# A change to a kernel

A Trainium2 kernel in raw Bass. Each change is traced through the code before it is run; then its result is given, and at the end why.

## The inputs

From the reference program:

~~~python
kernel_name = 'mk_adaln_ffn_d1_seqx_r4_66b874'
~~~

The reference program's inputs, by name, type and shape:

~~~text
x: float32 [4, 512, 512]
cond_2048: float32 [4, 512]
L0_cond_W_emb: float32 [512, 1024]
L0_cond_b_emb: float32 [1024]
L0_cond_g_norm: float32 [512]
L0_cond_W_qkv: float32 [512, 1536]
L0_cond_g_q: float32 [32]
L0_cond_g_k: float32 [32]
L0_cond_W_out: float32 [512, 512]
L0_ffn_ln1_w: float32 [512]
L0_ffn_ln2_w: float32 [512]
L0_ffn_kv_d_w: float32 [512, 128]
L0_ffn_q_d_w: float32 [512, 128]
L0_ffn_k_u_w: float32 [128, 256]
L0_ffn_v_u_w: float32 [128, 512]
L0_ffn_q_u_w: float32 [128, 256]
L0_ffn_rope_k_w: float32 [512, 256]
L0_ffn_rope_q_w: float32 [128, 256]
L0_ffn_o_w: float32 [512, 512]
L0_ffn_sh_gate: float32 [512, 256]
L0_ffn_sh_up: float32 [512, 256]
L0_ffn_sh_down: float32 [256, 512]
L0_ffn_r_gate: float32 [7, 512, 256]
L0_ffn_r_up: float32 [7, 512, 256]
L0_ffn_r_down: float32 [7, 256, 512]
L0_ffn_router_w: float32 [512, 7]
L0_ffn_router_b: float32 [7]
~~~

## The kernel

This version passes the check below. Parts that the changes do not touch are left out, as marked.

~~~python
from contextlib import ExitStack
import math
import numpy as np
import concourse.bass as bass
from concourse import mybir
# ... lines 6 to 11 stand in the diff
P = 128
B, S, D = 4, 512, 512
NT, NC = S // P, D // P
H, DH = 16, 32
RD = DH // 2
LAT = 128
INNER = 256
NE, NR = 8, 7
NI = INNER // P
HPG, NG = P // DH, H * DH // P
SCALE = float(DH) ** -0.5
SCALING = 8.0
EPS_COND, EPS_FFN = 1e-6, 1e-5
NEG = -1e30
MAGIC = 0x5F3759DF
XSTACK = 3 * DH
NSTK = 8
VW = DH + 1
NPR = H // 2
HALF = P // 2
OW = HALF + VW
STEPS_P = 2 * NT
NB = 2 * B
STEPS_H = H * NT
NSTEPS = NB * STEPS_H
# ... lines 37 to 39 left out
GROUP = 4
NX = 2 * GROUP
def phase(k):
    return 1 if k < B else 2
# ... lines 44 to 54 left out
def beside_heads(k):
    i, j, after, at = k - 1, k + 1, k + 2, {}
# ... lines 57 to 62 left out
    if i >= 0:
        put((5,), [("back", i, NPR - 1)])
        put((8,), [("turn_o", i, NC - 1)])
        put((23, 27, 31, 35) if phase(j) == 1 else (25, 29, 33, 37), each("out", i, NT))
        if phase(i) == 2:
# ... lines 68 to 77 left out
    if j < NB and phase(j) == 1:
# ... lines 79 to 93 left out
    if after < NB:
        square, norm, scale = normalize(after)
        if phase(j) == 1:
# ... lines 97 to 121 left out
def head_step(M):
    k, m = divmod(M, STEPS_H)
    p, n = divmod(m, STEPS_P)
    return k, 2 * p + n % 2, n // 2
# ... lines 126 to 137 left out
for M_ in range(NSTEPS):
    IN_ORDER += [("max", max_turn(M_))] if max_turn(M_) else []
    IN_ORDER += BESIDE[M_ // STEPS_H].get(M_ % STEPS_H, [])
# ... lines 141 to 148 left out
NROUTED = (2 * B * S - NR) // P + NR
# ... lines 150 to 157 left out
PAY = 3
SMALL_AT, TILES_AT, TILES_SIZE = 1152, 8160, 24576
WEIGHTS_AT, SBUF_END = TILES_AT + TILES_SIZE, 229344
class Ring:
    def __init__(self, name, sem, banks, no=None):
# ... lines 163 to 167 left out
    def bank(self, m):
        return self.banks[self.item(m) % self.n]
# ... lines 170 to 176 left out
    def wait_read(self, eng, m):
        m = self.item(m)
        eng.wait_ge(self.free[m % self.n], m // self.n + 1)
    def filled(self, ins, m):
        ins.then_inc(self.full[self.item(m) % self.n], 1)
    def cleared(self, ins, m):
        ins.then_inc(self.free[self.item(m) % self.n], 1)
def build(nc, x_d, cond_d, wemb_d, bemb_d, gnorm_d, wqkv_d, gq_d, gk_d, wout_d, ln1_d, ln2_d, kvd_d,
          qd_d, ku_d, vu_d, qu_d, rk_d, rq_d, ow_d, gate_d, up_d, down_d, rw_d, rb_d, cos_d, sin_d,
          out_d):
    dram = lambda name, shape: nc.dram_tensor(name, shape, F32, kind="Internal").ap()
    x1_s = dram("x1_s", (B, P, NT, D))
    acc_s = dram("acc_s", (B * S + SPARE, D))
    acc2_s = dram("acc2_s", (B * S + SPARE, D))
    x2_s = dram("x2_s", (B * S + SPARE, D))
    by_batch = lambda t: t[0:B * S].rearrange("(b t p) n -> b p t n", t=NT, p=P)
    split_s = dram("split_s", (NG, P, 4, S))
    with ExitStack() as ctx:
        sem = lambda name: ctx.enter_context(nc.semaphore(name))
        psum = ctx.enter_context(nc.psum_tensor("psum", [P, 8, 512], F32))
        at = lambda name, where, shape, dt=F32: nc.alloc_sbuf_tensor_at(name, shape, dt, offset=where)
        class Strip:
            def __init__(self, where):
                self.where = where
            def __call__(self, name, shape, dt=F32):
                t = at(name, self.where, shape, dt)
# ... lines 203 to 214 stand in the diff
        sst2, rst2 = small("sst2", [P, NT]), small("rst2", [P, 2, NT])
        rsh = small("rsh", [P, 2, NT * 2 * H])
        nmax, rden = small("nmax", [P, 2, 2 * NT]), small("rden", [P, 2, NT, 2])
        rwh, rwl = small("rwh", [P, NC, NE], F32R), small("rwl", [P, NC, NE], F32R)
        rb = small("rb", [P, NE])
        row_of = small("row_of_slot", [P, NROUTED], I32)
        w_of = small("weight_of_slot", [P, NROUTED])
        expert_of = small("expert_of_tile", [P, NROUTED], I32)
        assert small.where <= TILES_AT
        heads_ = Strip(TILES_AT)
        qk = heads_("qk", [P, NT, 2 * D])
        xt = heads_("xt", [P, NT, D])
        assert heads_.where == TILES_AT + TILES_SIZE
        tiles = Strip(TILES_AT)
        xg = tiles("tile_rows", [P, 2, D])
        xth, xtl = tiles("tile_x_hi", [P, 2, NC, P], F32R), tiles("tile_x_lo", [P, 2, NC, P], F32R)
        hth, htl = tiles("tile_h_hi", [P, 2, NI, P], F32R), tiles("tile_h_lo", [P, 2, NI, P], F32R)
        sg, hv = tiles("tile_gate", [P, 2, INNER]), tiles("tile_h", [P, 2, INNER])
        yb = tiles("tile_y", [P, 2, D])
        assert tiles.where == TILES_AT + TILES_SIZE
        first = Strip(WEIGHTS_AT)
# ... lines 236 to 242 left out
        kqh, kql = second("kq_hi", [P, 2, S], F32R), second("kq_lo", [P, 2, S], F32R)
# ... lines 244 to 250 left out
        split = rest("split", [P, 4, S], F32R)
        probs = rest("probs", [P, NX, S])
        vals = [rest(f"vals{n}", [P, NT, H, VW]) for n in range(2)]
        vs = rest("vs", [P, 2, S])
        stack = rest("stack", [P, 2, NSTK, S], F32R)
        oh, ol = rest("o_hi", [P, NC, S], F32R), rest("o_lo", [P, NC, S], F32R)
        oc = rest("o_chunk", [P, 2, NT, P])
        ev = rest("o_pair", [P, 2, S])
        mrow = rest("max_rows", [P, P], F32R)
        yt = rest("yt", [P, NT, D])
        xh, xl = rest("xh", [P, NC, S], F32R), rest("xl", [P, NC, S], F32R)
        junk = rest("junk", [P, S])
# ... lines 263 to 266 left out
        wemb = at("w_emb", rest.where - 4 * (2 * NT * RD + NT * 2 * H + S + 2 * NC * S), [P, NC, 2 * D])
# ... lines 268 to 274 left out
        assert rest.where <= last_.where <= SBUF_END
        work = Strip(last_.where - ew_size * 2 * NR)
        onehot = at("row_onehot", work.where, [P, 2, NT, P], F32R)
        passed = at("tile_ends_passed", work.where, [P, NROUTED, NR - 1])
        top = work("top", [P, 2, B * NT, NE])
        tied = work("router_ties", [P, B * NT, NE])
        counts = [work(f"counts{i}", [P, 8 + B * NT, NE]) for i in range(3)]
        work.where = last_.where - ew_size * 2 * NR + 4 * 2 * NT * P
        load = work("tile_payload", [P, 2, NT, PAY, NROUTED], F32R)
        payload = work("payload", [P, 2, B * NT, PAY])
        spare1 = work("spare_plus_1", [P, 1])
        best, low = work("best", [P, 2, B * NT]), work("lowest", [P, B * NT])
        wsum, wtop = work("wsum", [P, 2, B * NT]), work("wtop", [P, 2, B * NT])
        count_i, tiles_i = work("count_int", [P, NE], I32), work("tiles_int", [P, NE], I32)
        ends = [work(f"tile_ends{i}", [P, 8 + NE]) for i in range(3)]
        slot = work("slot", [P, 2, B * NT])
        slot_i, part_i = work("slot_int", [P, 2, B * NT], I32), work("part_int", [P, 2, 2, B * NT], I32)
        part = work("part", [P, 2, 2, B * NT])
        ones = work("ones", [P, P])
        upto, tok1 = work("upto", [P, P]), work("token_plus_1", [P, B * NT])
        ef, rf, rtmp = work("expert_f", [P, NROUTED]), work("row_f", [P, NROUTED]), work("row_tmp", [P, NROUTED])
        assert work.where <= last_.where - ew_size * (2 * NR - 1)
        final = Strip(WEIGHTS_AT)
        sum2, sum1 = final("second_sums", [P, B, NT, D]), final("first_sums", [P, B, NT, D])
        v_ld, v2_ld = sem("vectors_loaded"), sem("small_tables_loaded")
        c_ok, r_ok, m_ok = sem("constants_ready"), sem("rounded_constants_ready"), sem("vals_and_stack_set")
        ones_ok = sem("ones_set")
        step = sem("dve_steps")
        vT, wemb_ld, mod_mm = sem("vectors_turned"), sem("w_emb_loaded"), sem("modulation_product")
        rw_ok, rw_hi, rw_lo = (sem(f"router_weights_{x}") for x in ("scaled", "hi", "lo"))
        spare_set = sem("spare_rows_set")
        w1_ld = [sem(f"w1_loaded{c}") for c in range(2)]
        w1_hi, w1_lo = sem("w1_hi_ready"), sem("w1_lo_ready")
        o1_ld, o1_id, o1_hi, o1_lo = (sem(f"wout_{x}") for x in ("loaded", "plus_identity", "hi_ready", "lo_ready"))
        w2_ld, w2_sc, w2_hi, w2_lo = (sem(f"w2_{x}") for x in ("loaded", "scaled", "hi_ready", "lo_ready"))
        o2_ld, o2_hi, o2_lo = (sem(f"wo_{x}") for x in ("loaded", "hi_ready", "lo_ready"))
        x_ld, x_sq, x_n = sem("x_loaded"), sem("x_squares"), sem("x_normalized")
        h_sq, h_n = sem("h_squares"), sem("h_normalized")
        hi_ok = sem("hi_of_psum")
        v_ok, v_hi, v_lo = sem("value_ready"), sem("value_hi"), sem("value_lo")
        qk_ok = sem("qk_copied")
        hsq, hsum = sem("head_squares"), sem("head_square_sums")
        h_sc = sem("heads_scaled")
        rot_in, rot, rot_add = sem("rotary_inputs"), sem("rotary_terms"), sem("rotary_added")
        k_st, q_st = sem("split_k_stored"), sem("split_q_stored")
        stack_ld, rows_ld = [sem(f"stack_loaded{i}") for i in range(4)], [sem(f"max_rows_loaded{i}") for i in range(2)]
        pv_mm = sem("pv_products")
        y1_st = sem("x1_stored")
        r_ld, acc_ok, acc_st, x2_st = sem("residuals_loaded"), sem("acc_ready"), sem("acc_stored"), sem("x2_rows_stored")
        lg_ok = sem("logits_ready")
        ring = Ring("ring", sem, (0, 1), RING_NO)
        sq = Ring("scores", sem, (2, 3, 6))
        sk = Ring("scoresT", sem, (4, 5))
        o = Ring("pv", sem, (7,))
        es_ld, es_hi, es_lo = (sem(f"shared_{x}") for x in ("loaded", "hi", "lo"))
        er_ld = [sem(f"expert{e}_loaded") for e in range(NR)]
        er_hi, er_lo, er_lo2 = (sem(f"expert_{x}") for x in ("hi", "lo_by_pool", "lo_by_dve"))
        xg_ld, y_st = ([sem(f"tile_{x}{i}") for i in range(2)] for x in ("rows_loaded", "stored"))
        xg_got, y_added = ([sem(f"tile_{x}{i}") for i in range(2)] for x in ("rows_gathered", "added"))
        t_mm, x_hi, x_lo = (sem(f"tile_{x}") for x in ("turned", "x_hi", "x_lo"))
        g_mm, g_silu, h_v = (sem(f"tile_{x}") for x in ("gate_up", "silu", "h"))
        h_mm, h_hi, h_lo = (sem(f"tile_{x}") for x in ("h_turned", "h_hi", "h_lo"))
        y_mm, y_out = sem("tile_down"), sem("tile_y")
        g_exp, g_step, g_mm_r = sem("router_exp"), sem("router_steps"), sem("router_products")
        routed, out_st = sem("slots_ready"), sem("output_stored")
        experts_known = sem("expert_of_tile_ready")
        sum2_ld, sum_ld = sem("second_sums_loaded"), [sem(f"sums_loaded{b}") for b in range(B)]
        summed = sem("sums_added")
        XB, GB, HB, YB = (4, 5), (2, 3), 6, 7
        X2_SLOT, ROUTER_SLOT, CHOOSE_SLOT, COUNT_SLOT, READ_SLOT = 1, 2, 3, 5, 12
        STEP_CONST, STEP_FIRST, STEP_COUNTED, STEP_PLACED, STEP_SLOTS, STEP_CHUNK = 11, 20, 30, 42, 48, 3
        HI_EARLY = {0: ((1, 0), (1, 1)), 1: ((3, 0),), 2: ((3, 1),), 3: ((3, 2),), 4: ((2, 0),), 5: ((2, 2),), 6: ((4, 1),),
                    7: ((5, 0),), 8: ((5, 2),), 9: ((6, 1),), 13: ((0, 1),)}
        HI_LATE = {0: ((1, 2),), 4: ((2, 1),), 5: ((4, 0),), 6: ((4, 2),), 7: ((5, 1),), 8: ((6, 0),), 9: ((6, 2),),
                   12: ((0, 0),), 13: ((0, 2),)}
        TABLE_MID, TABLE_LATE = {8: (0,), 9: (2,), 10: (3,), 11: (5,), 12: (6, 7)}, {8: (1,), 10: (4,)}
        CHUNKS = 2 * B
        side = psum[:, 0, :]
        hit = side[:, 0:NT * NROUTED].rearrange("p (j n) -> p j n", n=NROUTED)
        upto_p = side[:, 160:160 + P]
        prob = side[:, 288:288 + B * NT * NE].rearrange("p (j e) -> p j e", e=NE)
        slot_e = side[:, 288:288 + B * NT * NE].rearrange("p (j e) -> p j e", e=NE)
        def step_chunk(n):
            return STEP_SLOTS + (n + 1) * STEP_CHUNK
        CONSTANTS, MEMORY = 9, 4
        def before(key, kind):
            return sum(x[0] == kind for x in IN_ORDER[:IN_ORDER.index(key)])
        W2_D, W2_KU, W2_Q, W2_VU = 0, 2048, 2304, 2816
        W2_CUT = [(n * 512, 512) for n in range(6)] + [(3072, 256)]
        def wait_stack(eng, p):
            eng.wait_ge(stack_ld[p % 4], 96 * (p // 4 + (1 if p % 4 else 2)))
        FIRST_PARTS, FIRST_SIDE = {"k": {0: 2, 1: 2, 2: 3}, "q": {0: 0, 1: 1, 2: 0}}, {"k": 1, "q": 0}
        block = ctx.enter_context(nc.Block())
        @block.sync
        def _(sp):
            def split_no(j, g):
                return NG * j + g + 1
            def store_k(j, g):
                ring.wait_read(sp, ("turn", j, g, "k"))
                if j:
                    for a in range(2):
                        wait_stack(sp, NPR * (j - 1) + 2 * g + a)
                sp.dma_start(split_s[g][:, 2:4], split[:, 2:4, :].bitcast(F32)).then_inc(k_st, 16)
            def store_q(j, g):
                if j < B:
                    sp.wait_ge(v_lo, VALUE_NO["turn", j, g, "q"] + 1)
                else:
                    ring.wait_read(sp, ("turn", j, g, "q"))
                sp.dma_start(split_s[g][:, 0:2], split[:, 0:2, :].bitcast(F32)).then_inc(q_st, 16)
            def load_pair(k, q):
                p = NPR * k + q
                if p >= 4:
                    sk.wait_full(sp, STEPS_P * (p - 4) + STEPS_P - 1)
# ... lines 388 to 448 left out
            sp.wait_ge(c_ok, CONSTANTS)
            for t_ in (acc_s, acc2_s, x2_s):
                sp.dma_start(t_[B * S:, :], oh[:, 0, :].bitcast(F32)).then_inc(spare_set, 16)
# ... lines 452 to 461 left out
            for k in range(NB):
                i, j = k - 1, k + 1
                for m in range(STEPS_H):
                    if max_turn(k * STEPS_H + m) is not None:
                        place_rows(max_turn(k * STEPS_H + m))
# ... lines 467 to 476 left out
                    if i >= 0 and phase(i) == 1 and m == 46:
                        store_x1(i)
                    if i >= 0 and phase(i) == 2 and m == 46:
                        store_acc(i)
                    if i >= 0 and phase(i) == 2 and m == 54:
# ... lines 482 to 517 left out
            sk.wait_full(sp, NSTEPS - 1)
# ... lines 519 to 559 left out
        def _(pe):
            def three(out, lhs, rhs, ready=None):
                n = len(lhs)
                for i, ((ah, al), (bh, bl)) in enumerate(zip(lhs, rhs)):
# ... lines 564 to 567 left out
                    last = nc.tensor.matmul(out, ah, bl, start=False, stop=(i == n - 1))
                return last
            def turn(key, src):
                ring.wait_free(pe, key)
                for t in range(NT):
                    last = nc.tensor.transpose(psum[:, ring.bank(key), t * P:(t + 1) * P], src(t), ident[:, :])
                ring.filled(last, key)
            def product(key, lhs, rhs, ready=None):
                ring.wait_free(pe, key)
                n = rhs[0][0].shape[-1]
                ring.filled(three(psum[:, ring.bank(key), 0:n], lhs, rhs, ready), key)
# ... lines 579 to 595 left out
            def beside(key):
# ... lines 597 to 610 left out
                elif kind == "qk":
# ... lines 612 to 621 left out
                    else:
                        ring.wait_free(pe, key)
                        three(psum[:, ring.bank(key), 0:256], [latent(0, t)], [w2(W2_KU, 256)])
                        ring.filled(three(psum[:, ring.bank(key), 256:512], tokens(t), w2d(256, 256)), key)
# ... lines 626 to 639 left out
                elif kind == "back":
# ... lines 641 to 643 left out
                    for t in range(NT):
                        last = nc.tensor.transpose(psum[:, ring.bank(key), t * P:t * P + OW],
                                                   ev[0:OW, p % 2, t * P:(t + 1) * P], ident[0:OW, 0:OW])
                    ring.filled(last, key)
# ... lines 648 to 668 left out
                elif kind == "upto":
                    pe.wait_ge(ones_ok, 1)
                    ring.wait_free(pe, key)
                    bank = ring.bank(key)
                    nc.tensor.matmul(psum[:, bank, 0:P], ones[:, :], below[:, :], start=True, stop=True)
                    ring.filled(nc.tensor.matmul(psum[:, bank, P:P + 1], below[:, :], ones[:, 0:1], start=True, stop=True), key)
                elif kind == "router":
                    if at_[0] == 0:
# ... lines 677 to 681 left out
                        last = three(psum[0:NE, ring.bank(key), :], [(rwh[:, c, :], rwl[:, c, :]) for c in range(NC)], chans())
                    else:
                        ring.wait_read(pe, ("router", j, 0))
                        ring.wait_free(pe, key)
                        for t in range(NT):
                            last = nc.tensor.transpose(psum[:, ring.bank(key), t * NE:(t + 1) * NE],
                                                       junk[0:NE, t * P:(t + 1) * P], ident[0:NE, 0:NE])
                    ring.filled(last, key)
            def scores(M):
                k, h, t = head_step(M)
                if M % STEPS_P == 0:
                    wait_stack(pe, M // STEPS_P)
                sq.wait_free(pe, M)
                n = (t + 1) * P if phase(k) == 2 else S
                st = stack[0:XSTACK, :, h % NSTK]
                sq.filled(nc.tensor.matmul(psum[:, sq.bank(M), 0:n], st[:, 0, t * P:(t + 1) * P], st[:, 1, 0:n],
                                           start=True, stop=True), M)
            def turn_max(p):
                key = ("max", p)
                ring.wait_free(pe, key)
                for m in (STEPS_P - 2, STEPS_P - 1):
                    sq.wait_read(pe, STEPS_P * p + m)
                ring.filled(nc.tensor.transpose(psum[0:2 * NT, ring.bank(key), 0:P], nmax[:, p % 2, :], ident[:, :]), key)
            def scores_t(M):
                k, h, t = head_step(M)
                if M % STEPS_P == 0:
                    p = M // STEPS_P
                    pe.wait_ge(rows_ld[p % 2], 16 * (p // 2 + 1))
                sk.wait_free(pe, M)
                masked = phase(k) == 2
                lo = t * P if masked else 0
                bank = sk.bank(M)
                st = stack[0:XSTACK + 1, :, h % NSTK]
# ... lines 715 to 721 stand in the diff
                p, side = M // STEPS_P, h % 2 * HALF
                if M % STEPS_P == 0:
                    o.wait_free(pe, p)
                if M % STEPS_H == 0:
                    for n in (NT - 2, NT - 1):
                        ring.wait_read(pe, ("v", k, n))
                sk.wait_read(pe, M)
                lo = t * P if phase(k) == 2 else 0
                nc.tensor.matmul(psum[side:side + VW, o.bank(p), lo:S], vals[k % 2][:, t, h, :], probs[:, M % NX, lo:S],
                                 start=(t == 0), stop=(t == NT - 1)).then_inc(pv_mm, 1)
            pe.wait_ge(c_ok, CONSTANTS)
            pe.wait_ge(v_ld, 6 * 16)
            nc.tensor.transpose(psum[:, 2, 0:34], vrow[0:34, :], ident[0:34, 0:34]).then_inc(vT, 1)
            pe.wait_ge(step, 1)
            pe.wait_ge(wemb_ld, 32)
            for m in range(2 * NC):
                for c in range(NC):
                    last = nc.tensor.matmul(psum[:, 3, m * B:(m + 1) * B], wemb[:, c, m * P:(m + 1) * P],
                                            vcol[:, c:16:4], start=(c == 0), stop=(c == NC - 1))
            last.then_inc(mod_mm, 1)
            for key in FIRST:
                if key in RING_NO:
                    beside(key)
            pe.wait_ge(r_ok, 2)
            pe.wait_ge(m_ok, MEMORY)
            for M in range(LEAD):
                scores(M)
                if M == STEPS_P + 1:
                    turn_max(0)
            for M in range(NSTEPS + LAG):
                if M + LEAD < NSTEPS:
                    scores(M + LEAD)
                if M < NSTEPS:
                    if max_turn(M) is not None:
                        turn_max(max_turn(M))
                    scores_t(M)
                if (M - LAG) % GROUP == GROUP - 1 and M > LAG:
                    for n in range(GROUP):
                        pv(M - LAG - GROUP + 1 + n)
                if M < NSTEPS:
                    for key in BESIDE[M // STEPS_H].get(M % STEPS_H, ()):
                        if key in RING_NO:
                            beside(key)
            def tile_turn(i):
                if i in ROUTED:
                    pe.wait_ge(xg_got[i % 2], 16 * (ROUTED.index(i) // 2 + 1))
                else:
                    pe.wait_ge(xg_ld[i % 2], 16 * (i // 2 + 1))
                if i >= 2:
                    pe.wait_ge(x_lo, i - 1)
                else:
                    sk.wait_read(pe, NSTEPS - 2 + i)
                for c in range(NC):
                    last = nc.tensor.transpose(psum[:, XB[i % 2], c * P:(c + 1) * P], xg[:, i % 2, c * P:(c + 1) * P],
                                               ident[:, :])
                last.then_inc(t_mm, 1)
# ... lines 778 to 782 left out
            def gate_up(i, half):
# ... lines 784 to 800 left out
                for c in (2 * half, 2 * half + 1):
# ... lines 802 to 804 left out
                    last = nc.tensor.matmul(out, xth[:, q, c, :], weight(i, 1, c), start=False, stop=(c == NC - 1))
                if half == 1:
                    last.then_inc(g_mm, 1)
            def turn_h(i):
# ... lines 809 to 814 left out
                for n in range(NI):
                    last = nc.tensor.transpose(psum[:, HB, (q * NI + n) * P:(q * NI + n + 1) * P],
                                               hv[:, q, n * P:(n + 1) * P], ident[:, :])
                last.then_inc(h_mm, 1)
            def down(i):
# ... lines 820 to 825 left out
                for n in range(NI):
# ... lines 827 to 829 left out
                    last = nc.tensor.matmul(out, hth[:, q, n, :], weight(i, 1, NC + n), start=False, stop=(n == NI - 1))
                last.then_inc(y_mm, 1)
# ... lines 832 to 838 left out
            def table_product(n):
                pe.wait_ge(g_step, step_chunk(n))
                for j in range(NT):
                    last = nc.tensor.matmul(psum[:, 1, 0:PAY * NROUTED], onehot[:, n % 2, j, :],
                                            load[:, n % 2, j].rearrange("p a n -> p (a n)"),
                                            start=(n == 0 and j == 0), stop=(n == CHUNKS - 1 and j == NT - 1))
                last.then_inc(g_mm_r, 1)
# ... lines 846 to 879 left out
        def _(act):
            def copy(out, src):
                return nc.scalar.activation(out, src, ACT.Copy)
            def bank_of(key):
                ring.wait_full(act, key)
                return psum[:, ring.bank(key), :]
            def hi_of(key, out):
                copy(out, bank_of(key)).then_inc(hi_ok, 1)
            def hi_of_value(key, out):
                n = VALUE_NO[key]
                act.wait_ge(v_ok, n + 1)
                copy(out, vs[:, n % 2, :]).then_inc(v_hi, 1)
            def beside(key):
# ... lines 893 to 925 left out
                elif kind == "qk":
                    n, = at_
                    t, c = divmod(n, 2)
                    if j < B:
                        ring.cleared(copy(qk[:, t, c * D:(c + 1) * D], bank_of(key)), key)
                    else:
                        bank = bank_of(key)
                        copy(qk[:, t, c * D:(c + 1) * D].rearrange("p (h d) -> p h d", d=DH)[:, :, 0:RD],
                             bank[:, 0:H * RD].rearrange("p (h d) -> p h d", d=RD)).then_inc(qk_ok, 1)
# ... lines 935 to 937 left out
                        ring.cleared(copy(rp[:, c, :], bank[:, H * RD:]), key)
                elif kind == "v":
                    t, = at_
                    if j >= 2:
                        act.wait_ge(pv_mm, STEPS_H * (j - 1))
                    ring.cleared(copy(vals[j % 2][:, t, :, 0:DH], bank_of(key).rearrange("p (h d) -> p h d", d=DH)), key)
# ... lines 944 to 964 left out
            def max_rows(p):
                key = ("max", p)
                ring.cleared(copy(mrow[DH * (p % 2):DH * (p % 2) + 2 * NT, :], bank_of(key)[0:2 * NT, 0:P]), key)
            def pair_out(p):
                act.wait_ge(pv_mm, STEPS_P * (p + 1))
                if p >= 2:
                    ring.wait_full(act, ("back", *divmod(p - 2, NPR)))
                o.cleared(copy(ev[0:OW, p % 2, :], psum[0:OW, o.bank(p), :]), p)
            def weights(key):
                kind, n = key
                if kind == "wo1":
                    act.wait_ge(o1_id, n + 1)
                    copy(o1h[:, n, :], o1_raw[:, n, :]).then_inc(o1_hi, 1)
                elif kind == "w2":
                    at_, width = W2_CUT[n]
                    if n < NC:
                        act.wait_ge(w2_sc, n + 1)
                    else:
                        act.wait_ge(w2_ld, 7 * 16)
                    copy(w2h[:, at_:at_ + width], w2_raw[:, at_:at_ + width]).then_inc(w2_hi, 1)
                elif kind == "wo2":
                    act.wait_ge(o2_ld, 32)
                    copy(o2h[:, n, :], o2_raw[:, n, :]).then_inc(o2_hi, 1)
                else:
                    act.wait_ge(es_ld, 48)
                    copy(esh[:, n, :], es_raw[:, n, :]).then_inc(es_hi, 1)
            act.wait_ge(vT, 1)
# ... lines 992 to 998 stand in the diff
                act.wait_ge(w1_ld[c // 2], 32)
                copy(w1h[:, c, :], w1_raw[:, c, :]).then_inc(w1_hi, 1)
            for key in FIRST[NT:]:
                beside(key)
                if key == ("turn", 0, 0, "k"):
                    ring.wait_read(act, key)
                    place_first("k")
                    act.wait_ge(v_lo, VALUE_NO["turn", 0, 0, "q"] + 1)
                    place_first("q")
                if key == ("v", 0, 0):
                    act.wait_ge(rw_ok, 1)
                    copy(rwh[:, :, :], rwt[:, :, :]).then_inc(rw_hi, 1)
            max_rows(0)
            ring.wait_read(act, ("max", 0))
            act.dma_start(stack[XSTACK:XSTACK + 1, 0, 0:2, :].bitcast(F32).rearrange("a h (t c) -> a (h t) c", c=P),
                          mrow[0:2 * NT, :].bitcast(F32)).then_inc(rows_ld[0], 16)
            for M in range(NSTEPS):
                k, m = divmod(M, STEPS_H)
                sk.wait_full(act, M)
                if M >= NX:
                    act.wait_ge(pv_mm, M - NX + 1)
                lo = head_step(M)[2] * P if phase(k) == 2 else 0
                sk.cleared(nc.scalar.activation(probs[:, M % NX, lo:S], psum[:, sk.bank(M), lo:S], ACT.Exp, scale=SCALE), M)
# ... lines 1022 to 1069 left out
                beside(("square2", LAST, t))
            for s in range(NTILES):
                hi_of_h(s)
                if s + 2 < NTILES:
                    hi_of_x(s + 2)
                if s == X2_SLOT:
                    beside(("x2", LAST, 0))
                    beside(("x2", LAST, 1))
                if s + 1 < NTILES:
                    silu(s + 1)
                if s == X2_SLOT:
                    beside(("x2", LAST, 2))
                    beside(("x2", LAST, 3))
                for e, c in HI_EARLY.get(s, ()):
                    split_expert(e, c)
                if s < NSHARED:
                    shared_out(s)
                if s == CHOOSE_SLOT - 1:
                    act.wait_ge(lg_ok, B)
                    nc.scalar.activation(tied[:, :, :], logits[:, :, :], ACT.Exp, scale=-1.0).then_inc(g_exp, 1)
                for e, c in HI_LATE.get(s, ()):
                    split_expert(e, c)
        @block.gpsimd
        def _(pool):
            nc.gpsimd.memset(ident[:, :], 0.0).then_inc(c_ok, 1)
            nc.gpsimd.memset(vs[:, :, 0:P], 0.0).then_inc(c_ok, 1)
            nc.gpsimd.memset(causal[:, :], 0.0).then_inc(c_ok, 1)
            nc.gpsimd.memset(below[:, :], 1.0).then_inc(c_ok, 1)
            pool.wait_ge(c_ok, 4)
            nc.gpsimd.affine_select(out=ident[:, :], in_=ident[:, :], compare_op=ALU.not_equal, fill=1.0, base=0,
                                    pattern=[[-1, P]], channel_multiplier=1).then_inc(c_ok, 1)
            nc.gpsimd.affine_select(out=vs[:, 0, 0:P], in_=vs[:, 0, 0:P], compare_op=ALU.is_ge, fill=NEG, base=0,
                                    pattern=[[1, P]], channel_multiplier=-1).then_inc(c_ok, 1)
            nc.gpsimd.affine_select(out=causal[:, S - P:], in_=causal[:, S - P:], compare_op=ALU.is_ge, fill=NEG, base=0,
                                    pattern=[[-1, P]], channel_multiplier=1).then_inc(c_ok, 1)
            nc.gpsimd.affine_select(out=below[:, :], in_=below[:, :], compare_op=ALU.is_ge, fill=0.0, base=-1,
                                    pattern=[[1, P]], channel_multiplier=-1).then_inc(c_ok, 1)
            nc.gpsimd.memset(oh[:, 0, :].bitcast(F32), 0.0).then_inc(c_ok, 1)
            pool.wait_ge(c_ok, CONSTANTS)
            def lo_of_value(key, hi, out):
                n = VALUE_NO[key]
                pool.wait_ge(v_hi, n + 1)
                nc.gpsimd.tensor_tensor(out, vs[:, n % 2, :], hi.bitcast(F32), ALU.subtract).then_inc(v_lo, 1)
            def beside(key):
                kind, j, *at_ = key
                if kind == "x" and j < B:
                    c, = at_
                    lo_of_value(key, xh[:, c, :], xl[:, c, :])
                elif kind == "turn" and j < B and at_[1] == "q":
                    lo_of_value(key, split[:, 0, :], split[:, 1, :])
                elif kind == "qk" and j < B:
                    n, = at_
                    t, c = divmod(n, 2)
                    ring.wait_read(pool, key)
                    n += 2 * NT * j
                    if n >= 2:
                        pool.wait_ge(hsum, n - 1)
# ... lines 1127 to 1129 left out
                    nc.gpsimd.tensor_tensor(vs[:, n % 2, :], src, src, ALU.mult).then_inc(hsq, 1)
                elif kind == "rope":
# ... lines 1132 to 1135 left out
                    r = lambda a: vs[:, n % 2, a * 256:(a + 1) * 256].rearrange("p (h d) -> p h d", d=RD)
# ... lines 1137 to 1146 left out
                kind, n = key
                if kind == "wo1":
                    pool.wait_ge(o1_hi, n + 1)
                    nc.gpsimd.tensor_tensor(o1l[:, n, :], o1_raw[:, n, :], o1h[:, n, :].bitcast(F32),
                                            ALU.subtract).then_inc(o1_lo, 1)
                elif kind == "w2":
                    at_, width = W2_CUT[n]
                    pool.wait_ge(w2_hi, n + 1)
                    nc.gpsimd.tensor_tensor(w2l[:, at_:at_ + width], w2_raw[:, at_:at_ + width],
                                            w2h[:, at_:at_ + width].bitcast(F32), ALU.subtract).then_inc(w2_lo, 1)
                elif kind == "wo2":
                    pool.wait_ge(o2_hi, n + 1)
                    nc.gpsimd.tensor_tensor(o2l[:, n, :], o2_raw[:, n, :], o2h[:, n, :].bitcast(F32),
                                            ALU.subtract).then_inc(o2_lo, 1)
                else:
                    pool.wait_ge(es_hi, n + 1)
                    nc.gpsimd.tensor_tensor(esl[:, n, :], es_raw[:, n, :], esh[:, n, :].bitcast(F32),
                                            ALU.subtract).then_inc(es_lo, 1)
            for key in FIRST:
                beside(key)
            pool.wait_ge(o1_ld, 16)
            for n in range(NC):
                d = o1_raw[:, n, n * P:(n + 1) * P]
                nc.gpsimd.tensor_tensor(d, d, ident[:, :], ALU.add).then_inc(o1_id, 1)
            for k in range(NB):
                for m in range(STEPS_H):
                    for key in BESIDE[k].get(m, ()):
                        if key[0] in ("wo1", "w2", "wo2", "ws"):
                            weights(key)
                        else:
                            beside(key)
            for t in range(NT):
                beside(("out", LAST, t))
            def split_expert(e, c):
                pool.wait_ge(er_hi, 3 * EXPERT_ORDER.index(e) + c + 1)
                nc.gpsimd.tensor_tensor(erl[:, e, 2 * c:2 * c + 2, :], ew_raw[e][:, 2 * c:2 * c + 2, :],
                                        erh[:, e, 2 * c:2 * c + 2, :].bitcast(F32), ALU.subtract).then_inc(er_lo, 1)
            def gather(i):
                r = ROUTED.index(i)
                pool.wait_ge(t_mm, i - 1)
                nc.gpsimd.indirect_dma_start(xg[:, i % 2, :], None, x2_s[:, :],
                                             bass.IndirectOffsetOnAxis(ap=row_of[:, r:r + 1], axis=0))\
                    .then_inc(xg_got[i % 2], 16)
            def scatter(i):
                r = ROUTED.index(i)
                pool.wait_ge(y_out, i + 1)
                if r == 0:
                    for q in range(2):
                        pool.wait_ge(y_st[q], 16 * (NSHARED // 2))
                if r >= 2:
# ... lines 1197 to 1223 left out
        def _(dve):
# ... lines 1225 to 1247 left out
            def lo_of(key, hi, out):
                dve.wait_ge(hi_ok, HI_NO[key] + 1)
                ring.cleared(V.tensor_tensor(out, psum[:, ring.bank(key), :], hi.bitcast(F32), ALU.subtract), key)
            def value(key, s1, s2):
# ... lines 1252 to 1255 left out
                src = psum[:, ring.bank(key), :]
                if s2 is None:
                    V.tensor_scalar(vs[:, n % 2, :], src, s1, None, ALU.mult).then_inc(v_ok, 1)
                else:
                    V.tensor_scalar(vs[:, n % 2, :], src, s1, s2, ALU.mult, ALU.add).then_inc(v_ok, 1)
                dve.wait_ge(v_ok, n + 1)
                dve.sem_inc(ring.free[RING_NO[key] % 2], 1)
            def beside(key):
# ... lines 1264 to 1284 left out
                elif kind == "hsum":
# ... lines 1286 to 1289 left out
                    V.tensor_reduce(ssh[:, t, c * H:(c + 1) * H], vs[:, n % 2, :].rearrange("p (h d) -> p h d", d=DH),
# ... lines 1291 to 1302 left out
                elif kind == "rope":
# ... lines 1304 to 1312 left out
                    t1 = vs[:, n % 2, 0:256].rearrange("p (h d) -> p h d", d=RD)
                    t2 = vs[:, n % 2, 256:512].rearrange("p (h d) -> p h d", d=RD)
# ... lines 1315 to 1329 left out
                elif kind == "back":
                    p, = at_
                    ring.wait_full(dve, key)
                    src = psum[:, ring.bank(key), :].rearrange("p (t a d) -> p t a d", a=2, d=HALF)
# ... lines 1334 to 1338 left out
                elif kind == "out":
                    t, = at_
                    ring.wait_full(dve, key)
                    if j < B:
                        if t == 0:
                            dve.wait_ge(y1_st, 16 * j)
                        ring.cleared(V.tensor_copy(yt[:, t, :], psum[:, ring.bank(key), :]), key)
                    else:
                        if t == 0:
                            dve.wait_ge(r_ld, 32 * (j - B + 1))
                        ring.cleared(V.tensor_tensor(res[:, t, :], psum[:, ring.bank(key), :], res[:, t, :], ALU.add), key)
# ... lines 1350 to 1362 left out
                elif kind == "upto":
                    ring.wait_full(dve, key)
                    bank = ring.bank(key)
                    glink(V.tensor_copy(upto[:, :], psum[:, bank, 0:P]))
                    glink(V.tensor_scalar(tok1[:, :], upto[:, 0:B * NT], float(P), 1.0, ALU.mult, ALU.add))
                    glink(V.tensor_scalar(spare1[:, :], psum[:, bank, P:P + 1], float(B * S + 1), None, ALU.add))
                    glink(V.tensor_tensor(tok1[:, :], tok1[:, :], psum[:, bank, P:P + 1].broadcast_to([P, B * NT]), ALU.add))
# ... lines 1370 to 1377 left out
                elif kind == "router":
                    ring.wait_full(dve, key)
                    if at_[0] == 0:
                        ring.cleared(V.tensor_copy(junk[0:NE, :], psum[0:NE, ring.bank(key), :]), key)
                    else:
                        V.tensor_tensor(logits[:, (j - B) * NT:(j - B + 1) * NT, :],
                                        psum[:, ring.bank(key), 0:NT * NE].rearrange("p (t e) -> p t e", e=NE),
# ... lines 1385 to 1387 left out
            def maximum(M):
                k, h, t = head_step(M)
# ... lines 1390 to 1392 left out
                if phase(k) == 1:
                    sq.cleared(V.tensor_reduce(out, psum[:, sq.bank(M), :], AX.X, ALU.max, negate=True), M)
                else:
                    x = psum[:, sq.bank(M), 0:(t + 1) * P]
                    sq.cleared(V.tensor_tensor_reduce(out=x, in0=x, in1=causal[:, (NT - 1 - t) * P:], scale=-1.0, scalar=-NEG,
                                                      op0=ALU.add, op1=ALU.min, accum_out=out), M)
            for n in range(2):
                V.memset(vals[n][:, :, :, :], 1.0).then_inc(m_ok, 1)
            V.memset(stack[XSTACK:XSTACK + 1, 1, :, :].bitcast(F32), 1.0).then_inc(m_ok, 1)
            V.memset(psum[DH:HALF, o.banks[0], :], 0.0).then_inc(m_ok, 1)
            dve.wait_ge(vT, 1)
            link(V.tensor_copy(vcol[:, 0:34], psum[:, 2, 0:34]))
            link(V.tensor_tensor(gqk[:, :], vcol[:, 32:33], vcol[:, 33:34], ALU.mult))
            link(V.memset(rwt[:, :, NR:NE], 0.0))
            link(V.memset(rb[:, NR:NE], 0.0))
            for key in FIRST[NT:3 * NT]:
                beside(key)
            for c in range(NC):
                dve.wait_ge(w1_hi, c + 1)
                V.tensor_tensor(w1l[:, c, :], w1_raw[:, c, :], w1h[:, c, :].bitcast(F32), ALU.subtract).then_inc(w1_lo, 1)
            dve.wait_ge(mod_mm, 1)
            link(V.tensor_tensor(modall[:, :, :], psum[:, 3, 0:2 * NC * B].rearrange("p (m b) -> p b m", b=B),
                                 vcol[:, 16:16 + 2 * NC].unsqueeze(1).broadcast_to([P, B, 2 * NC]), ALU.add))
            link(V.scalar_tensor_tensor(out=modall[:, :, 0:NC], in0=modall[:, :, 0:NC], scalar=1.0,
                                        in1=vcol[:, 24:24 + NC].unsqueeze(1).broadcast_to([P, B, NC]),
                                        op0=ALU.add, op1=ALU.mult))
            dve.wait_ge(r_ok, 2)
            for key in FIRST[3 * NT:]:
                beside(key)
                if key == ("hnorm", 0, 3):
                    dve.wait_ge(v2_ld, 64)
                    dve.sem_inc(rw_ok, 1)
                if key == ("turn", 0, 0, "k"):
                    dve.wait_ge(rw_hi, 1)
                    V.tensor_tensor(rwl[:, :, :], rwt[:, :, :], rwh[:, :, :].bitcast(F32), ALU.subtract).then_inc(rw_lo, 1)
            for M in range(LEAD):
                maximum(M)
            for M in range(NSTEPS):
                if M + LEAD < NSTEPS:
                    maximum(M + LEAD)
                if M < NSTEPS:
                    k, m = divmod(M, STEPS_H)
                    for key in BESIDE[k].get(m, ()):
                        if key[0] == "w2":
                            n = key[1]
                            if n < NC:
                                dve.wait_ge(w2_ld, 7 * 16)
                                w = w2_raw[:, n * 512:(n + 1) * 512]
                                V.tensor_scalar(w, w, vcol[:, 28 + n:29 + n], None, ALU.mult).then_inc(w2_sc, 1)
                        elif key[0] not in ("wo1", "wo2", "ws"):
                            beside(key)
# ... lines 1444 to 1550 left out
            def find_experts():
                glink(V.tensor_tensor(passed[:, :, :], upto_p[:, 0:NROUTED].unsqueeze(2).broadcast_to([P, NROUTED, NR - 1]),
                                      ends[1][:, 8:8 + NR - 1].unsqueeze(1).broadcast_to([P, NROUTED, NR - 1]), ALU.is_ge))
# ... lines 1554 to 1640 left out
def rope_tables():
    half = RD // 2
    freq = (1.0 / np.float32(10000.0) ** (np.arange(0, RD, 2, dtype=np.float32) / np.float32(RD))).astype(np.float32)
    ang = np.outer(np.arange(S, dtype=np.float32), freq).astype(np.float32)
    cos, sin = np.cos(ang), np.sin(ang)
    return (np.concatenate([cos, cos], 1).astype(np.float32), np.concatenate([-sin, sin], 1).astype(np.float32))
def kernel(**inputs):
# ... lines 1648 to 1661 left out
    args.append(nc.dram_tensor("out_dram", (B, S, D), F32, kind="ExternalOutput").ap())
# ... lines 1663 to 1665 left out
~~~

## The check

Each version is built for the chip and then run in the instruction-level simulator with its race detector on. The run must end, and the outputs must be finite and agree with the reference within bounds. A version can fail by a data race, a semaphore race, a deadlock, NaN or inf, wrong values, a read of memory that it has not written, or a refusal by the build. The simulator fills memory that was never written with NaN and refuses most reads of bytes that still belong to an earlier tile.

## Change 1, to the kernel above

~~~diff
--- before.py
+++ after.py
@@ -6,6 +6,7 @@
 F32 = mybir.dt.float32
 F32R = mybir.dt.float32r
 I32 = mybir.dt.int32
+BF16 = mybir.dt.bfloat16
 ALU = mybir.AluOpType
 ACT = mybir.ActivationFunctionType
 AX = mybir.AxisListType
@@ -203,12 +204,12 @@
                 self.where += -(-math.prod(shape[1:]) * 4 // 32) * 32
                 return t
         small = Strip(SMALL_AT)
-        ident, identr = small("ident", [P, P]), small("identr", [P, P], F32R)
+        ident, identb = small("ident", [P, P]), small("ident_bf16", [P, P], BF16)
         below = small("below", [P, P])
         causal = small("causal", [P, S])
         vcol = small("vcol", [P, 38])
         logits = small("logits", [P, B * NT, NE])
-        mask = small("mask", [P, P], F32R)
+        mask = small("mask", [P, P], BF16)
         modall = small("modall", [P, B, 2 * NC])
         gqk = small("gqk", [P, 1])
         sst, rst = small("sst", [P, NT]), small("rst", [P, 2, NT])
@@ -715,7 +716,7 @@
                 last = nc.tensor.matmul(psum[:, bank, lo:S], st[:, 1, t * P:(t + 1) * P], st[:, 0, lo:S],
                                         start=True, stop=not masked)
                 if masked:
-                    last = nc.tensor.matmul(psum[:, bank, lo:lo + P], identr[:, :], mask[:, :], start=False, stop=True)
+                    last = nc.tensor.matmul(psum[:, bank, lo:lo + P], identb[:, :], mask[:, :], start=False, stop=True)
                 sk.filled(last, M)
             def pv(M):
                 k, h, t = head_step(M)
@@ -992,7 +993,7 @@
             for t in range(NT):
                 beside(FIRST[t])
             act.wait_ge(c_ok, CONSTANTS)
-            copy(identr[:, :], ident[:, :]).then_inc(r_ok, 1)
+            copy(identb[:, :], ident[:, :]).then_inc(r_ok, 1)
             copy(mask[:, :], vs[:, 0, 0:P]).then_inc(r_ok, 1)
             act.wait_ge(m_ok, MEMORY)
             for c in range(NC):
~~~

### Trace

1. The hunks, in order.
   - Header: adds the name `BF16 = mybir.dt.bfloat16`.
   - Strip `small`: `identr` [P, P] F32R becomes `identb`, named "ident_bf16", [P, P] BF16; `mask` [P, P] goes from F32R to BF16.
   - PE, `scores_t`: the masked second matmul takes `identb` and `mask`, into the bank of ring `sk` (4 or 5), columns `lo:lo + P`.
   - ACT prologue: `copy(identr...)` becomes `copy(identb[:, :], ident[:, :])`, still incrementing `r_ok`. The copy into `mask` is textually the same but now writes bf16.

2. Space. `Strip.__call__` advances by `-(-math.prod(shape[1:]) * 4 // 32) * 32`, with 4 bytes whatever the dtype. For [P, P] that is 512 bytes; a bf16 tile uses 256 of them. Every later offset in `small` is unchanged, so `assert small.where <= TILES_AT` holds as before. Starts remain multiples of 32, so the 2-byte alignment of a bf16 operand holds. No overlap arises, since the tiles only shrink.

3. Names. Does any left-out line still read `identr`? The printed uses of the old name are the allocation, the matmul and the copy, and all three change. The diff shows no other use; the left-out parts are described as untouched. The transposes printed use `ident`, which stays F32. Nothing printed leaves a dangling name.

4. Who writes the new bytes before the first read? ACT runs `act.wait_ge(c_ok, CONSTANTS)` with CONSTANTS = 9: four memsets, four affine_selects and the `oh` memset make 9. So `ident` and `vs[:, 0, 0:P]` are complete. Both copies then increment `r_ok` to 2. PE waits `pe.wait_ge(r_ok, 2)` before the LEAD loop, hence before any `scores_t`. The waits and counts are untouched. DVE also has `dve.wait_ge(r_ok, 2)` before later writes to `vs`. Order closed.

5. Values in bf16. `ident` holds 0.0 and 1.0, exact in bf16. `vs[:, 0, 0:P]` holds 0.0 where the affine value `c - p >= 0`, else NEG = -1e30. bf16 has fp32's exponent range, so -1e30 stays finite, off by less than 0.4 percent. The product is 1.0 * -1e30 plus 127 terms of 0 * (0 or -1e30), which are zero or -0.0; no inf * 0 occurs. Accumulation is fp32 in PSUM. The masked score is about -1e30, and with `scale=SCALE` = 32 ** -0.5, Exp receives about -1.8e29 and gives 0. The unmasked entries receive exactly 0. Results therefore equal the old ones.

6. Is a bf16 matmul legal in an accumulation group opened by an F32R one? The first matmul is `st[:, 1, t * P:(t + 1) * P], st[:, 0, lo:S]`, both F32R, `start=True, stop=not masked`; the second has `start=False, stop=True`. The operand dtypes belong to each instruction; the PSUM output is fp32 in both. Per the Trainium skill's PSUM page, a matmul without `first_mm` adds where the bit is set, and the first matmul set bits over `lo:S`, which contains `lo:lo + P`. At t = 0, lo = 0 and columns 0:128; at t = 3, lo = 384 and 384:512, the last columns. Both operands of the second matmul are bf16, so no mix of 4-byte and 2-byte operands inside one instruction exists. K = 128 partitions, M = 128, N = 128: within limits.

7. Does the builder object to low precision? ScalarE writes bf16 to SBUF, and the skill's engine page says its activation takes bf16 or fp32. The narrow-write rule concerns PSUM; these outputs are in SBUF. The copy is a plain activation with no accumulator output, so there is no low-precision accumulation. The matmul's bf16 operands are ordinary TensorE input. The skill does not say that a builder switch is required for bf16; F32R already needs rounded producers, and a bf16 producer is a converting write.

8. Does the changed dtype move the weight load? A bf16 stationary operand uses a separate LDWEIGHTS, whereas the F32R matmul loads its own. The skill says LDWEIGHTS may be pulled ahead of in-flight matmuls, but matmuls themselves stay in program order, so the group order holds. `identb` is never rewritten in printed lines, so an early load reads final bytes. `sk.filled(last, M)` attaches its increment to the second matmul, so ACT waits for both.

9. Partition split: the first matmul contracts over `XSTACK + 1` = 97 partitions, the second over 128. Both start at partition 0 and write the same bank and all 128 partitions, so there is no row-tile clash at different starts.

10. Weighing: the riskiest new access is the bf16 `mask` read added onto an F32R group. It closes on `pe.wait_ge(r_ok, 2)` for order and on the exponent range of bf16 for value. No fault is found, so the forecast is a pass, with a small residue for an unseen builder check.

Verdict before the run: it passes the check (chance of passing: 93 in 100).

### Result

The version passed the check. It also gave the right result on a Trainium2 chip.

## Why change 1 passed

A near version produced NaN or inf:

~~~text
NonfiniteError: dt.float32@psum_set+2048:[[4096, 128], [1, 512]]_acted has 317 nonfinite elements, 0.48370361328125%
~~~

From that version to this one (the hunks that bear on the fault; 8 others are left out):

~~~diff
--- before.py
+++ after.py
@@ -708,8 +710,13 @@
                     pe.wait_ge(rows_ld[p % 2], 16 * (p // 2 + 1))
                 sk.wait_free(pe, M)
-                lo = t * P if phase(k) == 2 else 0
+                masked = phase(k) == 2
+                lo = t * P if masked else 0
+                bank = sk.bank(M)
                 st = stack[0:XSTACK + 1, :, h % NSTK]
-                sk.filled(nc.tensor.matmul(psum[:, sk.bank(M), lo:S], st[:, 1, t * P:(t + 1) * P], st[:, 0, lo:S],
-                                           start=True, stop=True), M)
+                last = nc.tensor.matmul(psum[:, bank, lo:S], st[:, 1, t * P:(t + 1) * P], st[:, 0, lo:S],
+                                        start=True, stop=not masked)
+                if masked:
+                    last = nc.tensor.matmul(psum[:, bank, lo:lo + P], identb[:, :], mask[:, :], start=False, stop=True)
+                sk.filled(last, M)
             def pv(M):
                 k, h, t = head_step(M)
@@ -988,4 +994,6 @@
                 beside(FIRST[t])
             act.wait_ge(c_ok, CONSTANTS)
+            copy(identb[:, :], ident[:, :]).then_inc(r_ok, 1)
+            copy(mask[:, :], vs[:, 0, 0:P]).then_inc(r_ok, 1)
             act.wait_ge(m_ok, MEMORY)
             for c in range(NC):
@@ -1086,9 +1094,12 @@
         def _(pool):
             nc.gpsimd.memset(ident[:, :], 0.0).then_inc(c_ok, 1)
+            nc.gpsimd.memset(vs[:, :, 0:P], 0.0).then_inc(c_ok, 1)
             nc.gpsimd.memset(causal[:, :], 0.0).then_inc(c_ok, 1)
             nc.gpsimd.memset(below[:, :], 1.0).then_inc(c_ok, 1)
-            pool.wait_ge(c_ok, 3)
+            pool.wait_ge(c_ok, 4)
             nc.gpsimd.affine_select(out=ident[:, :], in_=ident[:, :], compare_op=ALU.not_equal, fill=1.0, base=0,
                                     pattern=[[-1, P]], channel_multiplier=1).then_inc(c_ok, 1)
+            nc.gpsimd.affine_select(out=vs[:, 0, 0:P], in_=vs[:, 0, 0:P], compare_op=ALU.is_ge, fill=NEG, base=0,
+                                    pattern=[[1, P]], channel_multiplier=-1).then_inc(c_ok, 1)
             nc.gpsimd.affine_select(out=causal[:, S - P:], in_=causal[:, S - P:], compare_op=ALU.is_ge, fill=NEG, base=0,
                                     pattern=[[-1, P]], channel_multiplier=1).then_inc(c_ok, 1)
@@ -1159,14 +1170,6 @@
                 d = o1_raw[:, n, n * P:(n + 1) * P]
                 nc.gpsimd.tensor_tensor(d, d, ident[:, :], ALU.add).then_inc(o1_id, 1)
-            def cut_ahead(M):
-                k, h, t = head_step(M)
-                sk.wait_read(pool, M)
-                x = probs[:, M % NX, t * P:(t + 1) * P]
-                nc.gpsimd.affine_select(out=x, in_=x, compare_op=ALU.is_ge, fill=0.0, base=0, pattern=[[1, P]],
-                                        channel_multiplier=-1).then_inc(cut, 1)
             for k in range(NB):
                 for m in range(STEPS_H):
-                    if phase(k) == 2:
-                        cut_ahead(k * STEPS_H + m)
                     for key in BESIDE[k].get(m, ()):
                         if key[0] in ("wo1", "w2", "wo2", "ws"):
~~~

The place most easily broken is Exp overflow on masked entries. In phase 2 the row maximum covers causal keys only: `in1=causal[:, (NT - 1 - t) * P:]` feeds `nmax`, which reaches `scores_t` through the extra stack row. A later key can score far above that maximum. `nc.tensor.matmul(psum[:, bank, lo:lo + P], identb[:, :], mask[:, :], start=False, stop=True)` adds about -1e30 before Exp, so Exp gives 0. bf16 keeps 0 and 1 exact and -1e30 finite; the value only has to be hugely negative.

The near version had no such matmul. It ran Exp on the raw scores and zeroed the future keys afterwards with `cut_ahead`, too late for the check on the activation itself.

The message fits: 317 of 128 × 512 = 65536 elements is 0.4837 percent. A row stride of 4096 matches 8 × 512 floats; if the offset 2048 is counted in elements too, it is bank 4, an `sk` bank. Likely this is a phase 2 step with t = 0, where `lo` is 0. The message names neither the step nor the instruction. The overflow rule comes from the code; the stop at a nonfinite activation comes from the message.

The trace in hindsight. The forecast was right. Step 5 decided it: finite -1e30 in bf16, no inf times 0, Exp gives 0; 1e30 × 32 ** -0.5 is about 1.8e29, as written. Step 4 recounts to 9 increments on `c_ok` and 2 on `r_ok`; step 9 to 97 partitions; step 2 to 512 and 256 bytes. Step 3 rested on left-out lines for other uses of `identr`, and step 4 in part for writers of `vs`. Step 7's "F32R already needs rounded producers" was a guess. The result settles the open doubts on builder acceptance and on a bf16 matmul joining an F32R group, in the simulator and, by the stated chip run, on trn2.

To carry over. When a mask added before Exp changes dtype, check that its constant stays finite and far below any score, that the identity stays exact, and that the mask still acts before Exp where the subtracted maximum covers only the unmasked keys.
